# A change to a kernel

A Trainium2 kernel in raw Bass. Each change is traced through the code before it is run; then its result is given, and at the end why.

## The inputs

From the reference program:

~~~python
kernel_name = 'mk_gnn_preln_d2_gnn_r8_5acd78'
~~~

The reference program's inputs, by name, type and shape:

~~~text
x: float32 [12500, 64]
src: int32 [212500]
dst: int32 [212500]
edge_attr_16: float32 [212500, 16]
edge_type_8: int32 [212500]
L0_gnn_edge_matrix: float32 [8, 4096]
L0_gnn_w_ih: float32 [192, 64]
L0_gnn_w_hh: float32 [192, 64]
L0_gnn_b_ih: float32 [192]
L0_gnn_b_hh: float32 [192]
L1_gnn_W_att1: float32 [144, 144]
L1_gnn_b_att1: float32 [144]
L1_gnn_W_att2: float32 [1, 144]
L1_gnn_b_att2: float32 [1]
L1_gnn_W_lin: float32 [64, 64]
L1_gnn_b_lin: float32 [64]
L1_gnn_W_ih: float32 [192, 64]
L1_gnn_b_ih: float32 [192]
L1_gnn_W_hh: float32 [192, 64]
L1_gnn_b_hh: float32 [192]
~~~

## The kernel

This version passes the check below. Parts that the changes do not touch are left out, as marked.

~~~python
import concourse.bass as bass
from concourse import mybir
from contextlib import ExitStack
P = 128
N_NODES = 12500
N_EDGES = 212500
HID = 64
ATTR = 16
TYPES = 8
GATES = 3 * HID
H1 = 2 * HID + ATTR
BANK = 512
N_WIN = -(-N_NODES // P)
NW = 4 * -(-N_WIN // 4)
# ... lines 15 to 18 left out
TILES = SLOTS // P
# ... lines 20 to 23 left out
NS = 4
BODY = GV * NS
VISITS = BODY * -(-(-(-N_EDGES // P) + N_WIN - 1) // BODY)
LOOPS = VISITS // BODY
CS = 6
# ... lines 29 to 37 left out
REC0 = 2
# ... lines 39 to 43 left out
PARTS = 3
PW = PARTS * H1 // 2
# ... lines 46 to 48 left out
BIAS = BIAS0 + HID + GATES + HID
# ... lines 50 to 53 left out
EPS = 1.0e-5
# ... lines 55 to 60 left out
STREAMS = 4
HALVES = 2
R_STEP = HALVES * 4 + 1
STREAM_TILES = TILES // (STREAMS * HALVES)
RANK_LOOPS = STREAM_TILES // NS
G_LOOPS = NW // 4
G_PAIRS = 10
PAIR_LOOPS = NW // 2 // G_PAIRS
H_SLOTS = 5
# ... lines 70 to 75 stand in the diff
        self.eng, self.sem = eng, sem
        self.base = self.k = self.i = self.per = 0
    def body(self, i, per):
        if not self.per:
            self.base += self.k
        self.i, self.per, self.k = i, per, 0
    def end_body(self):
        assert self.k == self.per, (self.k, self.per)
        self.k = 0
    def end_loop(self, n):
        self.base += n * self.per
        self.i = self.per = self.k = 0
# ... lines 88 to 93 left out
    def link(self, ins):
        self.need(self.do(ins))
def first(i):
    return isinstance(i, int) and i == 0
def build(nc, x, src, dst, attr, etype, edge_matrix, w_ih0, w_hh0, b_ih0, b_hh0,
          w_att1, b_att1, w_att2, b_att2, w_lin, b_lin, w_ih1, b_ih1, w_hh1, b_hh1, out):
    f32, i32, bf16, u16 = mybir.dt.float32, mybir.dt.int32, mybir.dt.bfloat16, mybir.dt.uint16
    ALU = mybir.AluOpType
    ACT = mybir.ActivationFunctionType
    AX = mybir.AxisListType
    ENG = mybir.EngineType
    ds = bass.ds
# ... lines 106 to 108 left out
    def sem(name):
        return ctx.enter_context(nc.semaphore(name))
# ... lines 111 to 121 left out
    with ctx:
# ... lines 123 to 126 left out
        p_d = dram("src_part", [P, NW * PW])
        xs_d = dram("x_kept", [P, NW * HID])
        h_d = dram("h_kept", [P, NW * HID])
        h0T_d = dram("h0_turned", [HID, NW * P])
        hT_d = dram("h_turned", [HID, NW * P])
        rows_d = dram("rows_by_src", [SLOTS, ROW])
        sorted_d = dram("edges_by_dst", [SLOTS, SORT_ROW])
        wide = sb("wide", [P, max(NW * (HID + H1), N_WIN * PW)])
        xs = wide[:, 0:NW * HID].rearrange("p (w k) -> p w k", k=HID)
# ... lines 136 to 147 left out
        RING = 8700
        ring = sb("ring", [P, RING])
        ident = sb("ident", [P, P])
        iota = sb("iota", [P, P])
        ones = sb("ones", [P, P])
# ... lines 153 to 155 left out
        small = sb("small", [P, 512])
        zeros = sb("zeros", [P, 3 * ATTR])
        AT = sb("AT", [P, TYPES * HID])
        wst0 = sb("wst0", [P, HID + GATES])
# ... lines 160 to 162 left out
        wab = sb("wab", [P, 2 * H1])
# ... lines 164 to 172 left out
        eps_t = sb("eps_t", [P, 1])
# ... lines 174 to 186 left out
        seed = sb("seed", [P, HALVES * STREAMS, P])
        dbc = sb("dbc", [P, P])
        unsorted = sb("unsorted", [1, 1], i32)
        before = sb("before", [P, 1], i32)
        out_of_order = sb("out_of_order", [P, 1])
        at = [0]
        def part(t, n, limit):
            at[0] += n
            assert at[0] <= limit, at[0]
            return t[:, at[0] - n:at[0]]
# ... lines 197 to 208 left out
        src_T = scan
        swin_T = part(big, COLS // 2, NW * H1).bitcast(bf16)
        q_tab = big.rearrange("p (w j) -> p w j", j=H1)
# ... lines 212 to 233 left out
        h0m = ring[:, 6780:6780 + H_SLOTS * 2 * P].rearrange("p (s u n) -> p s u n", s=H_SLOTS, u=2)
        at[0] = 0
# ... lines 236 to 244 left out
        place_T = ring[:, 5100:5100 + TILES]
        at[0] = 0
# ... lines 247 to 254 left out
        at[0] = 0
# ... lines 256 to 264 left out
        C_zero, C_step = part(ring, GV, RING), part(ring, GV, RING)
        C_mn = part(ring, 1 + CS * GV, RING)
        at[0] = 0
        C_V = groups(h[:, :, :].rearrange("p w k -> p (w k)"), CS, ROW, NW * HID)
# ... lines 269 to 279 stand in the diff
        G_t = pairs(2 * HID)
        G_n, G_u, G_v, G_d, G_e = (pairs(HID) for _ in range(5))
        G_c = pairs(2 * HID)
        hm = big[:, 0:NW * P].rearrange("p (w n) -> p w n", n=P)
        has = part(ring, NW, RING)
# ... lines 285 to 287 left out
        bank = [banks[:, j * BANK:(j + 1) * BANK] for j in range(8)]
# ... lines 289 to 291 left out
        def by_window(j):
            return banks[:, j * BANK:(j + 2) * BANK].rearrange("p (u n) -> p u n", u=2)
        def two(b, k):
            return b[:, 0:2 * k].rearrange("p (u k) -> p u k", u=2)
        block = ctx.enter_context(nc.Block())
        own = {e: sem(f"{e}_step") for e in ("dve", "pool")}
        turns = {e: sem(f"{e}_turns") for e in ("dve", "pool", "pe", "act")}
        w_split, w_out, w_back, at_sub = sem("w_split"), sem("w_out"), sem("w_back"), sem("at_sub")
        r_T, r_c = sem("r_T"), sem("r_c")
        a_idx, s_is, s_kl, s_seed = sem("a_idx"), sem("s_is"), sem("s_kl"), sem("s_seed")
# ... lines 302 to 308 stand in the diff
        s_flagp, s_flag = sem("s_flagp"), sem("s_flag")
        d_step, d_attr, d_ready, d_sc, d_free, d_sent, d_back, d_ids = (
            sem(f"d_{k}") for k in ("step", "attr", "ready", "sc", "free", "sent", "back", "ids"))
        t_st, t_keep, a_g = sems("t_st", 2), sems("t_keep", 2), sems("a_g", NS)
# ... lines 313 to 323 stand in the diff
        b_pad, b_padout, b_sent = sem("b_pad"), sem("b_padout"), sem("b_sent")
        c_add, c_mn, c_N, c_kl, c_S, c_St, c_STc, c_pre, c_sp, c_pt, c_pc, c_MKt, c_df, c_cr, c_mg, c_d, c_p, c_W, c_ag, c_acc = (
            sem(f"c_{k}") for k in ("add", "mn", "N", "kl", "S", "St", "STc", "pre", "sp", "pt", "pc", "MKt", "df", "cr", "mg", "d", "p", "W", "ag", "acc"))
        c_raw, c_s, c_mm = sem("c_raw"), sem("c_s"), sem("c_mm")
# ... lines 328 to 335 stand in the diff
        N_CINIT = 8
        X_LOADS = [16, 32] + [0] * (CS - 2)
        H0_LOADS = [X_LOADS[j] + (16 * (NW // 2 // H_SLOTS) if j < H_SLOTS else 0) for j in range(CS)]
        C_LOADS = [H0_LOADS[j] + 16 * GV * C_LOOPS for j in range(CS)]
        def turn(eng, name):
            eng.sem_inc(turns[name], 1)
# ... lines 342 to 381 left out
        def run_ticks(eng, tick, depth, ch=None, per=0, ns=NS, loops=LOOPS):
            def body(i, slots, alive):
                for s in slots:
                    tick(i, s, {k: ((s - k) % ns, i if s >= k else i - 1) for k in range(depth) if alive(s, k)})
            def straight(i, slots, alive):
                body(i, slots, alive)
                if ch:
                    ch.base, ch.k = ch.base + ch.k, 0
            straight(0, range(ns), lambda s, k: s >= k)
            straight(1, range(ns), lambda s, k: True)
            if ch:
                ch.base -= 2 * per
            with eng.Fori(2, loops) as i:
                if ch:
                    ch.body(i, per)
                body(i, range(ns), lambda s, k: True)
                if ch:
                    ch.end_body()
            if ch:
                ch.end_loop(loops)
            straight(loops, range(depth - 1), lambda s, k: s < k)
        def written_out(tick, depth, n):
            for k in range(n + depth - 1):
                tick(k, {d: k - d for d in range(depth) if 0 <= k - d < n})
        def loop(eng, n, body, start=0):
            if start == 0:
                body(0)
                start = 1
            with eng.Fori(start, n) as i:
                body(i)
        def after(eng, s, t, j, back=0, slots=NS, incs=1):
# ... lines 413 to 415 left out
        def after_c(eng, s, t, j, back=0, incs=1):
            after(eng, s, t, j, back, CS, incs)
        def after_g(eng, s, t, j, back=0, incs=1):
            after(eng, s, t, j, back, G_PAIRS, incs)
        def after2(eng, s, t, j, back=0, incs=1):
            after(eng, s, t, j, back, 2, incs)
        @block.sync
        def _(sp):
# ... lines 424 to 476 left out
            def load_blocks(i):
                for j in range(2):
                    if not first(i):
                        sp.wait_ge(at_T, i * 2 * PARTS)
                    sp.dma_start(A_at[:, j, :].rearrange("p (t k) -> p t k", k=ATTR),
                                 at_src[ds(i * 2 + j, 1)].rearrange("a p t k -> (a p) t k")).then_inc(at_in[j], 16)
# ... lines 483 to 511 stand in the diff
                for s in range(NS):
                    r = regs(ENG.SP, wfirst, i * NS + s, TILES - GV, 1)
                    if not first(i):
                        sp.wait_ge(b_sc[s], 16 * GV * i)
                    sp.dma_start(B_at[:, s, :, :], attrT_t[ds(r[0], GV), :, :].rearrange("t k p -> k t p")).then_inc(b_in[s], 16)
            for k in range(EARLY):
                loop(sp, 4 * (k + 1), load_attrT, 4 * k)
                if k == 0:
                    sp.wait_ge(kept, 32)
                    for s in range(2):
                        sp.wait_ge(p_st[s], 32 * G_LOOPS)
                c = slice(k * NW * HID // EARLY, (k + 1) * NW * HID // EARLY)
                sp.dma_start(wide[:, c], p_d[:, c]).then_inc(p_back, 16)
            loop(sp, LOOPS, load_attrT, 4 * EARLY)
            sp.wait_ge(b_sent, 1)
            sp.wait_ge(b_padout, 32)
            sp.dma_start(wide[:, NW * HID:N_WIN * PW], p_d[:, NW * HID:N_WIN * PW]).then_inc(p_back, 16)
            sp.wait_ge(s_vtab, 2)
            def load_rows(i):
                for s in range(CS):
                    r = regs(ENG.SP, wtile, i * C_BODY + s * GV, TILES - 1)
                    after_c(sp, c_W, s, i, CS)
                    for u in range(GV):
                        sp.dma_start(C_V[:, s, u, :], tile_of(rows_t, r[u])).then_inc(c_in[s], 16)
            loop(sp, C_LOOPS, load_rows)
            n_w = 2 * G_PAIRS
            def back(c):
                sp.dma_start(hm[0:HID, c * n_w:(c + 1) * n_w, :].rearrange("p w n -> p (w n)"), hT_d[:, c * n_w * P:(c + 1) * n_w * P]).then_inc(c_in[c], 16)
                sp.dma_start(wide[:, c * n_w * HID:(c + 1) * n_w * HID], xs_d[:, c * n_w * HID:(c + 1) * n_w * HID]).then_inc(c_in[c], 16)
            def h_back(c):
                sp.dma_start(h[:, c * n_w:(c + 1) * n_w, :].rearrange("p w k -> p (w k)"), h_d[:, c * n_w * HID:(c + 1) * n_w * HID]).then_inc(c_in[c], 16)
# ... lines 543 to 548 left out
            for c in range(2, PAIR_LOOPS):
                back(c)
# ... lines 551 to 557 stand in the diff
            sp.wait_ge(s_final, 16 * (PAIR_LOOPS + 1))
        @block.gpsimd
        def _(pool):
# ... lines 561 to 563 left out
            g.memset(ones[:, :], 1.0).then_inc(s_const, 1)
            ch.link(g.memset(ident[:, :], 0.0))
            g.memset(eps_t[:, :], EPS).then_inc(s_const, 1)
# ... lines 567 to 599 left out
            def gather(i):
                for b in range(KEPT // GV):
# ... lines 602 to 607 left out
                    turn(pool, "pool")
                    for u in range(GV):
                        g.indirect_dma_start(
# ... lines 611 to 623 stand in the diff
                    after(pool, b_row, s, i, incs=2)
                    after(pool, b_pos, s, i, incs=2)
                    turn(pool, "pool")
# ... lines 627 to 692 left out
        def _(act):
# ... lines 694 to 703 left out
            for j, (_, n, _, outs) in enumerate(turned):
                for (lo, hi), to in outs:
                    a.copy(to, bank[j // 4][lo:hi, (j % 4) * P:(j % 4) * P + n]).then_inc(s_wcopied, 1)
# ... lines 707 to 713 stand in the diff
                for m in range(0, BLOCKS, 4):
                    c = min(4, BLOCKS - m)
                    last = a.copy(to[:, m:m + c, :], four(bank[4 + m // 4], P)[:, 0:c])
                last.then_inc(r_c, 1)
            std(1, slice(0, FIRST_W))
# ... lines 719 to 742 left out
            def pick(i, k=None):
                for s in range(NS):
# ... lines 745 to 749 left out
                    if k is not None and s < PARTS:
                        for j in range(2):
                            act.wait_ge(at_T, k * 2 * PARTS + 2 * s + j + 1)
                            if not first(k):
                                act.wait_ge(at_st[j * PARTS + s], 16 * k)
                            a.copy(A_atT[:, j, s, :], bank[6 + j][:, 0:P]).then_inc(at_cp, 1)
                        c = [n for n, pair in enumerate(PAIRS) if pair[0] == s]
                        for j in range(2):
                            act.wait_ge(at_cp, k * 2 * PARTS + 2 * s + j + 1)
                            act.dma_start(at_dst[ds(k * 2 + j, 1), :, c[0]:c[-1] + 1, :].rearrange("b q c p -> (b q) c p"),
                                          A_atT[:, j, s, :].unsqueeze(1).to_broadcast([P, len(c), P])).then_inc(at_st[j * PARTS + s], 16)
            pick(0)
            pick(1, 0)
# ... lines 763 to 801 stand in the diff
                    after(act, b_DT, s, i)
                    after(act, b_hr, s, i, NS)
                    a.copy(B_DT[:, s, :, :], four(bank_b[s % 2], P)).then_inc(b_DTc, 1)
# ... lines 805 to 815 left out
            def tick(i, s, stages):
# ... lines 817 to 835 left out
                if 0 in stages:
                    after_c(act, c_St, s, i)
                    after_c(act, c_mm, s, i, CS)
                    a.activation(C_STb[:, s, :, :], four(bank_b[0], P), ACT.Identity, bias=ones[:, 0:1], scale=-1.0).then_inc(c_STc, 1)
                if 2 in stages:
# ... lines 841 to 843 left out
                    a.copy(C_PT[0:PARTS * GV, t % 2, :], bank_b[1][0:PARTS * GV, 0:P]).then_inc(c_pc, 1)
            run_ticks(act, tick, 5, None, 0, CS, C_LOOPS)
# ... lines 846 to 862 stand in the diff
            mm = nc.tensor.matmul
            tr = nc.tensor.transpose
            pe.wait_ge(s_const, N_CONST)
            pe.wait_ge(s_w, 16 * N_WDMA)
            for j, (t, n, end, _) in enumerate(turned):
                tr(bank[j // 4][0:end, (j % 4) * P:(j % 4) * P + n], t, ident[0:n, 0:n]).then_inc(s_wT, 1)
            pe.wait_ge(s_wcopied, WCOPIES)
            mm(bank[5][:, 0:GATES], raw_lin, whh1T[:, :], start=True, stop=True).then_inc(s_fold, 1)
            pe.wait_ge(s_h, 1)
# ... lines 872 to 969 left out
            def rest(i, s):
# ... lines 971 to 1002 left out
            with pe.Fori(COUNT_LOOPS, COUNT_LOOPS + RANK_LOOPS) as i:
                sums0(i, True, True)
            with pe.Fori(COUNT_LOOPS + RANK_LOOPS, TILE_LOOPS) as i:
                sums0(i, True)
            with pe.Fori(TILE_LOOPS, LOOPS) as i:
# ... lines 1008 to 1053 stand in the diff
                    after(pe, b_D, s, i)
                    after(pe, b_DTc, s, i, 2)
                    for u in range(GV):
                        last = tr(bank_b[s % 2][:, u * P:(u + 1) * P], B_D[:, s, u, :], ident_b[:, :])
# ... lines 1058 to 1130 left out
            run_ticks(pe, tick, 6, None, 0, CS, C_LOOPS)
            pe.wait_ge(n_ones, 1)
            def update1(k, stages):
# ... lines 1134 to 1156 stand in the diff
            v = nc.vector
            ch = Chain(dve, own["dve"])
# ... lines 1159 to 1161 left out
            v.memset(xs[:, N_WIN - 1:NW, :], 0.0).then_inc(s_padded, 1)
            v.memset(before[:, :], 0).then_inc(s_padded, 1)
            v.memset(raw_lin, 0.0).then_inc(s_padded, 1)
            v.memset(wab[HID:P, :], 0.0).then_inc(s_padded, 1)
            v.memset(AT[HID:P, :], 0.0).then_inc(s_padded, 1)
            v.memset(t_hT[HID:P, :, :, :], 0.0).then_inc(s_padded, 1)
            v.memset(wst0[0:HID, 0:HID], 0.0).then_inc(s_padded, 1)
            v.memset(wst0[HID:P, GATES:BIAS0], 0.0).then_inc(s_padded, 1)
# ... lines 1170 to 1192 stand in the diff
            dve.wait_ge(c_in[1], X_LOADS[1])
            normalise(2, slice(FIRST_W, NW))
            def count(c, ids, out, w):
                c.link(v.tensor_scalar(out, ids, iota[:, ds(w, 1)], None, ALU.is_equal, ALU.add, accum_out=cnt[:, ds(w, 1)]))
# ... lines 1197 to 1221 left out
            total = brow[:, 0:BIAS]
# ... lines 1223 to 1449 left out
            def candidate(j, t, gates, sT, sV):
                after_g(dve, sT, t, j)
                ch.link(v.scalar_tensor_tensor(G_u[:, t % 2, :, :], G_t[:, t % 2, :, 0:HID], 1.0, gates[:, :, GATES:4 * HID], ALU.add, ALU.mult))
                v.scalar_tensor_tensor(G_v[:, t % 2, :, :], G_u[:, t % 2, :, :], 0.5, gates[:, :, 0:HID], ALU.mult, ALU.add).then_inc(sV, 1)
            def mix(j, t, hid, sN):
                after_g(dve, sN, t, j)
# ... lines 1456 to 1494 stand in the diff
                for s in range(NS):
                    r = regs(ENG.DVE, wtile, i * BODY + s * GV, TILES - 1)
                    kl = kl_all[:, ds(i * BODY + s * GV, GV)]
                    after(dve, b_DT, s, i, NS)
                    v.tensor_tensor(B_D[:, s, :, :], iota_b[:, :].unsqueeze(1).to_broadcast([P, GV, P]),
# ... lines 1500 to 1505 left out
                    ch.link(v.scalar_tensor_tensor(B_sh[:, s, :], B_rec[:, s, :, 1], -BIG, B_in[:, s, :], ALU.add, ALU.mult))
                    if not first(i):
                        dve.wait_ge(b_sc[s], 16 * GV * i)
                    v.tensor_copy(B_row[:, s, :, ROW_SRC], B_rec[:, s, :, 0]).then_inc(b_pos, 1)
                    v.tensor_scalar(B_pos[:, s, :], B_sh[:, s, :], BIG, None, ALU.add).then_inc(b_pos, 1)
                ch.end_body()
            dve.wait_ge(b_pad, 3)
            for s in range(2):
                dve.wait_ge(p_st[s], 32 * G_LOOPS)
            loop(dve, LOOPS, rows)
            ch.end_loop(LOOPS)
            dve.wait_ge(b_sent, 1)
            visit_table(1)
            v.memset(acc[:, :, :], 0.0).then_inc(c_init, 1)
            v.memset(sel, 0.0).then_inc(c_init, 1)
            dve.wait_ge(c_init, 2)
            v.tensor_copy(sel[0:PARTS * GV, :].rearrange("p (u n) -> p u n", u=GV),
                          sel_a[:, :].unsqueeze(2).to_broadcast([PARTS * GV, GV, P])).then_inc(c_init, 1)
            v.memset(C_PT, 0.0).then_inc(c_init, 1)
            v.memset(wbase_all[:, 0:1], -float(P)).then_inc(c_init, 1)
# ... lines 1526 to 1602 left out
            v.reciprocal(rden, tmp_w).then_inc(n_ones, 1)
            dve.wait_ge(n_ones, 1)
# ... lines 1605 to 1624 stand in the diff
        'L1_gnn_W_lin', 'L1_gnn_b_lin', 'L1_gnn_W_ih', 'L1_gnn_b_ih', 'L1_gnn_W_hh', 'L1_gnn_b_hh']
_OUTS = [((12500, 64), 'float32')]
# ... lines 1627 to 1643 left out
~~~

## The check

Each version is built for the chip and then run in the instruction-level simulator with its race detector on. The run must end, and the outputs must be finite and agree with the reference within bounds. A version can fail by a data race, a semaphore race, a deadlock, NaN or inf, wrong values, a read of memory that it has not written, or a refusal by the build. The simulator fills memory that was never written with NaN and refuses most reads of bytes that still belong to an earlier tile.

## Change 1, to the kernel above

~~~diff
--- before.py
+++ after.py
@@ -70,6 +70,13 @@
 FIRST_W = 20
 T_PAIRS = NW // 2
 AT_SQRT, AT_FLAG, AT_COUNTS, AT_SORT, AT_TURN, AT_BOUND = 7, 13, 16, 19, (22, 24), (27, 30, 32)
+G_GROUP = 5
+N_GROUPS = NW // 2 // G_GROUP
+G_NORM = (G_GROUP + 1, G_GROUP + 2, G_GROUP + 3, G_GROUP + 4)
+G_LAG = 2 * G_GROUP + 1
+G_SLOTS = NW // 2 + G_LAG + 2
+G_STORE = G_LAG + 5
+RSQRT_BITS = 0x5f3759df
 ROWS_A = 16 * ((P - 1) // 16)
 class Chain:
     def __init__(self, eng, sem):
@@ -269,11 +276,11 @@
         spare = acc_flat
         at[0] = 0
         recs1 = part(spare, TILES * 2, NW * HID).rearrange("p (t k) -> p t k", k=2)
-        P_in = part(spare, 4 * HID, NW * HID).rearrange("p (s u k) -> p s u k", s=2, u=2)
-        P_hT = part(spare, 4 * P, NW * HID).rearrange("p (s u k) -> p s u k", s=2, u=2)
-        at[0] = 0
-        P_out = part(ring, 4 * PW, RING).bitcast(bf16).rearrange("p (s u a k) -> p s u a k", s=2, u=2, a=PARTS)
-        P_rest = part(ring, 4 * H1, RING).rearrange("p (s u k) -> p s u k", s=2, u=2)
+        P_hT = AT[:, :].rearrange("p (s u k) -> p s u k", s=2, u=2)
+        P_out = seed[:, :, :].rearrange("p j n -> p (j n)")[:, 0:4 * PW].bitcast(bf16).rearrange("p (s u a k) -> p s u a k", s=2, u=2, a=PARTS)
+        P_raw = ring[:, 2304:2304 + 4 * H1].rearrange("p (s u k) -> p s u k", s=2, u=2)
+        P_rest = ring[:, 8190:8190 + 2 * H1].rearrange("p (u k) -> p u k", u=2)
+        G_sq = ring[:, 3072:3072 + 4 * G_GROUP * HID].rearrange("p (b w k) -> p b w k", b=2, k=HID)
         at[0] = 0
         def pairs(n):
             return part(ring, 4 * n, RING).rearrange("p (s u n) -> p s u n", s=2, u=2)
@@ -302,7 +309,7 @@
         r_H, r_mm, r_pos = sem("r_H"), sem("r_mm"), sem("r_pos")
         s_const, s_padded, s_ids, s_w, s_attr = (sem(f"s_{k}") for k in ("const", "padded", "ids", "w", "attr"))
         s_wT, s_wcopied = sem("s_wT"), sem("s_wcopied")
-        s_var, s_std, s_h = sem("s_var"), sem("s_std"), sem("s_h")
+        s_var, s_std, s_h, s_sq = sem("s_var"), sem("s_std"), sem("s_h"), sem("s_sq")
         s_kA = sem("s_kA")
         s_iotav = sem("s_iotav")
         s_cnt, s_tot, s_cc, s_vsums, s_vcols, s_vtab = (sem(f"s_{k}") for k in ("cnt", "tot", "cc", "vsums", "vcols", "vtab"))
@@ -313,11 +320,11 @@
         b_in, b_sc, c_in = sems("b_in", NS), sems("b_sc", NS), sems("c_in", CS)
         at_in, at_st = sems("at_in", 2), sems("at_st", 2 * PARTS)
         at_T, at_cp, s_constb = sem("at_T"), sem("at_cp"), sem("s_constb")
-        p_h, p_ones, p_T, p_Tc, p_mm, p_q, p_p, p_back = (sem(f"p_{k}") for k in ("h", "ones", "T", "Tc", "mm", "q", "p", "back"))
+        p_ones, p_raw, p_T, p_Tc, p_mm, p_q, p_p, p_back = (sem(f"p_{k}") for k in ("ones", "raw", "T", "Tc", "mm", "q", "p", "back"))
         p_st = sems("p_st", 2)
         t_T, t_Tc, t_mm, t_cp = (sem(f"t_{k}") for k in ("T", "Tc", "mm", "cp"))
         s_bd, s_bp = sem("s_bd"), sem("s_bp")
-        n_in, s_fold = sem("g1_in"), sem("s_fold")
+        n_in, s_fold, s_dev = sem("g1_in"), sem("s_fold"), sem("s_dev")
         a_D, a_mm = sem("a_D"), sem("a_mm")
         a_acc, a_zero, a_done = sem("a_acc"), sem("a_zero"), sem("a_done")
         b_D, b_pos, b_DT, b_DTc, b_hr, b_row = (sem(f"b_{k}") for k in ("D", "pos", "DT", "DTc", "hr", "row"))
@@ -328,8 +335,7 @@
         kept = sem("kept")
         c_init, c_new, c_pen = sem("c_init"), sem("c_new"), sem("c_pen")
         g_T, g_Tc, g_mm, g_t, g_v, g_n, g_x = (sem(f"g0_{k}") for k in ("T", "Tc", "mm", "t", "v", "n", "x"))
-        n_c, n_T, n_Tc, n_mm, n_t, n_v, n_n, n_x = (
-            sem(f"g1_{k}") for k in ("c", "T", "Tc", "mm", "t", "v", "n", "x"))
+        n_c = sem("g1_c")
         n_ones, s_final = sem("n_ones"), sem("s_final")
         N_CONST = 8
         N_CONSTB = 11
@@ -483,29 +489,28 @@
             loop(sp, AT_LOOPS, load_blocks)
             for b in range(2):
                 sp.wait_ge(t_keep[b], 32 * (T_PAIRS // 2))
-            def load_h0T(i):
-                for t in range(G_PAIRS):
-                    if not (first(i) and t < H_SLOTS):
-                        sp.wait_ge(g_mm, i * G_PAIRS + t - H_SLOTS + 1)
-                    sp.dma_start(h0m[0:HID, t % H_SLOTS, :, :].rearrange("p u n -> p (u n)"),
-                                 h0T_d[:, ds((i * G_PAIRS + t) * 2 * P, 2 * P)]).then_inc(c_in[t % H_SLOTS], 16)
-            loop(sp, PAIR_LOOPS, load_h0T)
-            def store_p(i):
-                for s in range(2):
-                    after2(sp, p_p, s, i)
-                    sp.dma_start(p_d[:, ds((i * 2 + s) * 2 * PW, 2 * PW)],
-                                 P_out[:, s, :, :, :].rearrange("p u a k -> p (u a k)").bitcast(f32)).then_inc(p_st[s], 16)
-                    sp.dma_start(hT_d[:, ds((i * 2 + s) * 2 * P, 2 * P)],
-                                 P_hT[0:HID, s, :, :].rearrange("p u k -> p (u k)")).then_inc(p_st[s], 16)
-            sp.wait_ge(g_x, 2 * G_LOOPS)
-            sp.dma_start(xs_d[:, :], wide[:, 0:NW * HID]).then_inc(kept, 16)
-            sp.wait_ge(s_h, 3)
+            for k in range(NW // 2 + G_STORE):
+                if k < NW // 2:
+                    if k >= H_SLOTS:
+                        sp.wait_ge(g_mm, k - H_SLOTS + 1)
+                    sp.dma_start(h0m[0:HID, k % H_SLOTS, :, :].rearrange("p u n -> p (u n)"),
+                                 h0T_d[:, k * 2 * P:(k + 1) * 2 * P]).then_inc(c_in[k % H_SLOTS], 16)
+                j = k - G_STORE
+                if j >= 0:
+                    sp.wait_ge(p_p, j + 1)
+                    sp.dma_start(p_d[:, j * 2 * PW:(j + 1) * 2 * PW],
+                                 P_out[:, j % 2, :, :, :].rearrange("p u a k -> p (u a k)").bitcast(f32)).then_inc(p_st[j % 2], 16)
+                    sp.dma_start(hT_d[:, j * 2 * P:(j + 1) * 2 * P],
+                                 P_hT[0:HID, j % 2, :, :].rearrange("p u k -> p (u k)")).then_inc(p_st[j % 2], 16)
+                if j == NW // 2 - G_STORE:
+                    sp.wait_ge(g_x, NW // 2)
+                    sp.dma_start(xs_d[:, :], wide[:, 0:NW * HID]).then_inc(kept, 16)
+            sp.wait_ge(s_h, 2 + N_GROUPS)
             sp.dma_start(h_d[:, :], h[:, :, :].rearrange("p w k -> p (w k)")).then_inc(kept, 16)
             sp.wait_ge(b_pad, 3)
             sp.dma_start(rows_d[N_EDGES:N_EDGES + 3 * P, :].rearrange("(p a) k -> p (a k)", a=3),
                          padrows.rearrange("p a k -> p (a k)")).then_inc(b_padout, 16)
             sp.dma_start(rows_d[N_EDGES + 3 * P:SLOTS, :], padrows[0:N_PAD - 3 * P, 0, :]).then_inc(b_padout, 16)
-            loop(sp, G_LOOPS, store_p)
             for stored in at_st:
                 sp.wait_ge(stored, 16 * AT_LOOPS)
             def load_attrT(i):
@@ -551,7 +556,7 @@
                 h_back(c)
             x_out = out[0:whole, :].rearrange("(w p) f -> p w f", p=P)
             for c in range(PAIR_LOOPS):
-                sp.wait_ge(n_x, (c + 1) * G_PAIRS)
+                sp.wait_ge(g_x, NW // 2 + (c + 1) * G_PAIRS)
                 k = slice(c * n_w, min((c + 1) * n_w, N_WIN - 1))
                 sp.dma_start(x_out[:, k, :], xs[:, k, :]).then_inc(s_final, 16)
             sp.dma_start(out[whole:N_NODES, :], xs[0:LAST_NODES, N_WIN - 1, :]).then_inc(s_final, 16)
@@ -611,13 +616,18 @@
                             out=A_g[:, b * GV + u, :], out_offset=None, in_=table[:, :],
                             in_offset=bass.IndirectOffsetOnAxis(ap=A_idx[:, s, u:u + 1], axis=0)).then_inc(a_g[s], 16)
             loop(pool, TILES // KEPT, gather)
-            pool.wait_ge(s_h, 3)
-            def copy_h2(i):
-                for s in range(2):
-                    after2(pool, p_T, s, i, 2)
-                    turn(pool, "pool")
-                    g.tensor_copy(P_in[:, s, :, :], h[:, ds(i * 4 + s * 2, 2), :]).then_inc(p_h, 1)
-            loop(pool, G_LOOPS, copy_h2)
+            for j in range(NW // 2):
+                t = j % 2
+                po = [P_out[:, t, :, k, :] for k in range(PARTS)]
+                pool.wait_ge(p_raw, j + 1)
+                if j >= 1:
+                    pool.wait_ge(p_p, j)
+                if j >= 2:
+                    pool.wait_ge(p_st[t], 32 * (j // 2))
+                ch.link(g.tensor_copy(po[0], P_raw[:, t, :, :]))
+                ch.link(g.tensor_tensor(P_rest, P_raw[:, t, :, :], po[0], ALU.subtract))
+                ch.link(g.tensor_copy(po[1], P_rest))
+                g.tensor_tensor(po[2], P_rest, po[1], ALU.subtract).then_inc(p_p, 1)
             pool.wait_ge(b_padout, 32)
             def send(i):
                 for s in range(NS):
@@ -707,7 +717,7 @@
             act.wait_ge(s_const, N_CONST)
             def std(k, w):
                 act.wait_ge(s_var, k)
-                a.activation(small[:, NW + w.start:NW + w.stop], small[:, w], ACT.Sqrt, bias=eps_t[:, :]).then_inc(s_std, 1)
+                a.activation(small[:, NW + w.start:NW + w.stop], small[:, w], ACT.Sqrt, bias=eps_t[:, :], scale=1.0 / HID).then_inc(s_std, 1)
             def copy_plane(k):
                 to = (src_T, idx_all)[k].rearrange("q (p j) -> q j p", j=BLOCKS)
                 act.wait_ge(r_T, k + 1)
@@ -763,39 +773,47 @@
             with act.Fori(2, AT_LOOPS) as i:
                 pick(i, i - 1)
             pick(None, AT_LOOPS - 1)
-            def update0(i, s, stages):
-                if 0 in stages:
-                    after_g(act, g_T, s, i)
-                    after_g(act, g_mm, s, i, H_SLOTS)
-                    a.copy(h0m[HID:P, s % H_SLOTS, :, :], two(bank[s % 2], P)[HID:P]).then_inc(g_Tc, 1)
-                if 2 in stages:
-                    t, j = stages[2]
-                    after_g(act, g_v, t, j)
-                    a.activation(G_n[:, t % 2, :, :], G_v[:, t % 2, :, :], ACT.Tanh).then_inc(g_n, 1)
-                if 1 in stages:
-                    t, j = stages[1]
-                    after_g(act, g_mm, t, j)
-                    after_g(act, g_x, t, j, 2)
-                    a.activation(G_t[:, t % 2, :, :], two(bank[2 + t % 2], 4 * HID)[:, :, HID:GATES], ACT.Tanh, scale=0.5).then_inc(g_t, 1)
-            run_ticks(act, update0, 3, None, 0, G_PAIRS, PAIR_LOOPS)
-            act.wait_ge(s_var, 3)
-            a.activation(small[:, NW:2 * NW], small[:, 0:NW], ACT.Sqrt, bias=eps_t[:, :]).then_inc(s_std, 1)
-            act.wait_ge(p_ones, 1)
-            act.wait_ge(r_pos, R_STEP * RANK_LOOPS)
-            a.copy(recs1[:, :, 0], src_T).then_inc(r_c, 1)
-            a.copy(recs1[:, :, 1], place_T).then_inc(r_c, 1)
-            act.wait_ge(r_c, 2 * REC0)
-            def tables1(i):
-                for s in range(2):
-                    after2(act, p_T, s, i)
-                    after2(act, p_mm, s, i, 2)
-                    if not first(i):
-                        act.wait_ge(p_st[s], 32 * i)
-                    a.copy(P_hT[0:HID, s, :, :], two(bank[s], P)[0:HID]).then_inc(p_Tc, 1)
-                for s in range(2):
-                    after2(act, p_mm, s, i)
-                    a.copy(q_tab[:, ds(i * 4 + s * 2, 2), :], two(bank[4 + s], H1)).then_inc(p_q, 1)
-            loop(act, G_LOOPS, tables1)
+            T = NW // 2
+            for k in range(G_SLOTS):
+                if k < T:
+                    act.wait_ge(g_T, k + 1)
+                    if k >= H_SLOTS:
+                        act.wait_ge(g_mm, k - H_SLOTS + 1)
+                    a.copy(h0m[HID:P, k % H_SLOTS, :, :], two(bank[k % 2], P)[HID:P]).then_inc(g_Tc, 1)
+                if 2 <= k < T + 2:
+                    act.wait_ge(g_v, k - 1)
+                    a.activation(G_n[:, k % 2, :, :], G_v[:, k % 2, :, :], ACT.Tanh).then_inc(g_n, 1)
+                if 1 <= k < T + 1:
+                    j = k - 1
+                    act.wait_ge(g_mm, j + 1)
+                    if j >= 2:
+                        act.wait_ge(g_x, j - 1)
+                    a.activation(G_t[:, j % 2, :, :], two(bank[2 + j % 2], 4 * HID)[:, :, HID:GATES], ACT.Tanh, scale=0.5).then_inc(g_t, 1)
+                if k == T + 1:
+                    act.wait_ge(r_pos, R_STEP * RANK_LOOPS)
+                    a.copy(recs1[:, :, 0], src_T).then_inc(r_c, 1)
+                    a.copy(recs1[:, :, 1], place_T).then_inc(r_c, 1)
+                    act.wait_ge(r_c, 2 * REC0)
+                g, step = divmod(k - G_NORM[1], G_GROUP)
+                if 0 <= g < N_GROUPS and step == 0:
+                    act.wait_ge(s_dev, g + 1)
+                    if g >= 2:
+                        act.wait_ge(s_var, 2 + g - 1)
+                    a.activation(G_sq[:, g % 2, :, :], h[:, 2 * g * G_GROUP:2 * (g + 1) * G_GROUP, :], ACT.Square).then_inc(s_sq, 1)
+                j = k - G_LAG
+                if 0 <= j < T:
+                    act.wait_ge(p_T, j + 1)
+                    if j >= 2:
+                        act.wait_ge(p_mm, j - 1)
+                        act.wait_ge(p_st[j % 2], 32 * (j // 2))
+                    a.copy(P_hT[0:HID, j % 2, :, :], two(bank[4], P)[0:HID]).then_inc(p_Tc, 1)
+                j = k - G_LAG - 1
+                if 0 <= j < T:
+                    act.wait_ge(p_mm, j + 1)
+                    if j >= 2:
+                        act.wait_ge(p_p, j - 1)
+                    a.copy(q_tab[:, 2 * j:2 * j + 2, :], by_window(5)[:, :, H1:2 * H1]).then_inc(p_q, 1)
+                    a.copy(P_raw[:, j % 2, :, :], by_window(5)[:, :, 0:H1]).then_inc(p_raw, 1)
             act.wait_ge(b_pad, 3)
             def rows(i, s, stages):
                 if 0 in stages:
@@ -846,17 +864,17 @@
             act.wait_ge(n_ones, 1)
             def update1(i, s, stages):
                 if 0 in stages:
-                    after_g(act, n_T, s, i)
-                    a.copy(hm[HID:P, ds((i * G_PAIRS + s) * 2, 2), :], two(bank[s % 2], P)[HID:P]).then_inc(n_Tc, 1)
+                    after_g(act, g_T, s, i + PAIR_LOOPS)
+                    a.copy(hm[HID:P, ds((i * G_PAIRS + s) * 2, 2), :], two(bank[s % 2], P)[HID:P]).then_inc(g_Tc, 1)
                 if 2 in stages:
                     t, j = stages[2]
-                    after_g(act, n_v, t, j)
-                    a.activation(G_n[:, t % 2, :, :], G_v[:, t % 2, :, :], ACT.Tanh).then_inc(n_n, 1)
+                    after_g(act, g_v, t, j + PAIR_LOOPS)
+                    a.activation(G_n[:, t % 2, :, :], G_v[:, t % 2, :, :], ACT.Tanh).then_inc(g_n, 1)
                 if 1 in stages:
                     t, j = stages[1]
-                    after_g(act, n_mm, t, j)
-                    after_g(act, n_x, t, j, 2)
-                    a.activation(G_t[:, t % 2, :, :], by_window(2 + 2 * (t % 2))[:, :, HID:GATES], ACT.Tanh, scale=0.5).then_inc(n_t, 1)
+                    after_g(act, g_mm, t, j + PAIR_LOOPS)
+                    after_g(act, g_x, t, j + PAIR_LOOPS, 2)
+                    a.activation(G_t[:, t % 2, :, :], by_window(2 + 2 * (t % 2))[:, :, HID:GATES], ACT.Tanh, scale=0.5).then_inc(g_t, 1)
             run_ticks(act, update1, 3, None, 0, G_PAIRS, PAIR_LOOPS)
         @block.tensor
         def _(pe):
@@ -1008,46 +1026,45 @@
                 sums0(i)
             pe.wait_ge(a_done, 1)
             pe.wait_ge(w_back, 16 * (1 + PARTS))
-            def update0(k, stages):
-                if 0 in stages:
+            T = NW // 2
+            pe.wait_ge(p_ones, 1)
+            for k in range(G_SLOTS):
+                if k < T:
                     if k >= 2:
                         pe.wait_ge(g_Tc, k - 1)
                     for u in range(2):
                         w = (2 * k + u) * (HID + 1)
                         last = tr(bank[k % 2][:, u * P:(u + 1) * P], acc_mem[:, w:w + 2 * HID], ident[:, :])
                     last.then_inc(g_T, 1)
-                if 1 in stages:
-                    k = stages[1]
-                    pe.wait_ge(g_Tc, k + 1)
-                    pe.wait_ge(c_in[k % H_SLOTS], X_LOADS[k % H_SLOTS] + 16 * (k // H_SLOTS + 1))
-                    if k >= 2:
-                        pe.wait_ge(g_x, k - 1)
+                j = k - 1
+                if 0 <= j < T:
+                    pe.wait_ge(g_Tc, j + 1)
+                    pe.wait_ge(c_in[j % H_SLOTS], X_LOADS[j % H_SLOTS] + 16 * (j // H_SLOTS + 1))
+                    if j >= 2:
+                        pe.wait_ge(g_x, j - 1)
                     for u in range(2):
-                        b = bank[2 + k % 2][:, u * 4 * HID:(u + 1) * 4 * HID]
+                        b = bank[2 + j % 2][:, u * 4 * HID:(u + 1) * 4 * HID]
                         mm(b, ones_b[:, :], bias3[:, 0:BIAS0], start=True, stop=False)
-                        last = mm(b, h0m[:, k % H_SLOTS, u, :], wst0[:, :], start=False, stop=True)
+                        last = mm(b, h0m[:, j % H_SLOTS, u, :], wst0[:, :], start=False, stop=True)
                     last.then_inc(g_mm, 1)
-            written_out(update0, 2, NW // 2)
-            pe.wait_ge(p_ones, 1)
-            def tables1(i):
-                for s in range(2):
-                    after2(pe, p_Tc, s, i, 2)
-                    after2(pe, p_h, s, i)
-                    turn(pe, "pe")
+                j = k - G_LAG
+                if 0 <= j < T:
+                    pe.wait_ge(s_h, 2 + j // G_GROUP + 1)
+                    if j >= 1:
+                        pe.wait_ge(p_Tc, j)
                     for u in range(2):
-                        last = tr(bank[s][0:HID, u * P:(u + 1) * P], P_in[:, s, u, :], ident[:, :])
+                        last = tr(bank[4][0:HID, u * P:(u + 1) * P], h[:, 2 * j + u, :], ident[:, :])
                     last.then_inc(p_T, 1)
-                for s in range(2):
-                    after2(pe, p_Tc, s, i)
-                    after2(pe, p_q, s, i, 2)
-                    after2(pe, p_p, s, i, 2)
+                j = k - G_LAG - 1
+                if 0 <= j < T:
+                    pe.wait_ge(p_Tc, j + 1)
+                    if j >= 1:
+                        pe.wait_ge(p_raw, j)
                     for u in range(2):
-                        mm(bank[2 + s][:, u * H1:(u + 1) * H1], P_hT[:, s, u, :], wab[:, 0:H1], start=True, stop=True)
-                        last = mm(bank[4 + s][:, u * H1:(u + 1) * H1], P_hT[:, s, u, :], wab[:, H1:2 * H1], start=True, stop=True)
+                        last = mm(bank[5 + u][:, 0:2 * H1], P_hT[:, j % 2, u, :], wab[:, :], start=True, stop=True)
                     last.then_inc(p_mm, 1)
-            loop(pe, G_LOOPS, tables1)
-            pe.wait_ge(p_q, 2 * G_LOOPS)
-            pe.wait_ge(p_p, 2 * G_LOOPS)
+            pe.wait_ge(p_q, NW // 2)
+            pe.wait_ge(p_p, NW // 2)
             pe.wait_ge(w_back, 16 * (1 + PARTS))
             def rows(i, s, stages):
                 if 0 in stages:
@@ -1134,23 +1151,23 @@
                 if 0 in stages:
                     pe.wait_ge(n_c, k + 1)
                     if k >= 2:
-                        pe.wait_ge(n_Tc, k - 1)
+                        pe.wait_ge(g_Tc, NW // 2 + k - 1)
                     for u in range(2):
                         last = tr(bank[k % 2][:, u * P:(u + 1) * P], G_c[:, k % 2, u, :], ident[:, :])
-                    last.then_inc(n_T, 1)
+                    last.then_inc(g_T, 1)
                 if 1 in stages:
                     k = stages[1]
                     if k % G_PAIRS == 0:
                         c = k // G_PAIRS
                         pe.wait_ge(c_in[c], C_LOADS[c] + 48)
-                    pe.wait_ge(n_Tc, k + 1)
+                    pe.wait_ge(g_Tc, NW // 2 + k + 1)
                     if k >= 2:
-                        pe.wait_ge(n_x, k - 1)
+                        pe.wait_ge(g_x, NW // 2 + k - 1)
                     for u in range(2):
                         b = bank[2 + 2 * (k % 2) + u]
                         mm(b[:, 0:BIAS - BIAS0], ones_b[:, :], bias3[:, BIAS0:BIAS], start=True, stop=False)
                         last = mm(b[:, 0:BIAS - BIAS0], hm[:, 2 * k + u, :], wst1[:, :], start=False, stop=True)
-                    last.then_inc(n_mm, 1)
+                    last.then_inc(g_mm, 1)
             written_out(update1, 2, NW // 2)
         @block.vector
         def _(dve):
@@ -1170,23 +1187,24 @@
             v.memset(wst1[0:HID, GATES:BIAS0 + HID], 0.0).then_inc(s_padded, 1)
             v.memset(wst1[HID:P, 0:HID], 0.0).then_inc(s_padded, 1)
             v.memset(bias3[:, :], 0.0).then_inc(s_padded, 1)
+            def per_row(t, n):
+                return t.unsqueeze(2).to_broadcast([P, n, HID])
+            def deviations(w, total, n):
+                ch.link(v.scalar_tensor_tensor(h[:, w, :], per_row(total, n), -1.0 / HID, xs[:, w, :], ALU.mult, ALU.add))
+            def scaled(w, std, n):
+                ch.link(v.reciprocal(std, std))
+                v.scalar_tensor_tensor(h[:, w, :], h[:, w, :], 0.0, per_row(std, n), ALU.max, ALU.mult).then_inc(s_h, 1)
             def normalise(k, w):
                 n = w.stop - w.start
                 flat = slice(w.start * HID, w.stop * HID)
                 sq = acc_flat[:, flat].rearrange("p (w k) -> p w k", k=HID)
                 var, std, mean = (small[:, j * NW + w.start:j * NW + w.stop] for j in range(3))
-                def bc(t):
-                    return t.unsqueeze(2).to_broadcast([P, n, HID])
                 ch.link(v.tensor_reduce(mean, xs[:, w, :], AX.X, ALU.add))
-                ch.link(v.tensor_scalar(mean, mean, 1.0 / HID, None, ALU.mult))
-                ch.link(v.tensor_tensor(h[:, w, :], xs[:, w, :], bc(mean), ALU.subtract))
+                deviations(w, mean, n)
                 ch.link(v.tensor_tensor(sq, h[:, w, :], h[:, w, :], ALU.mult))
-                ch.link(v.tensor_reduce(var, sq, AX.X, ALU.add))
-                v.tensor_scalar(var, var, 1.0 / HID, None, ALU.mult).then_inc(s_var, 1)
+                v.tensor_reduce(var, sq, AX.X, ALU.add).then_inc(s_var, 1)
                 dve.wait_ge(s_std, k)
-                ch.link(v.reciprocal(std, std))
-                ch.link(v.tensor_tensor(h[:, w, :], h[:, w, :], bc(std), ALU.mult))
-                v.tensor_scalar(h[:, w, :], h[:, w, :], 0.0, None, ALU.max).then_inc(s_h, 1)
+                scaled(w, std, n)
             dve.wait_ge(c_in[0], X_LOADS[0])
             normalise(1, slice(0, FIRST_W))
             dve.wait_ge(s_padded, N_PADDED)
@@ -1456,39 +1474,51 @@
                 ch.link(v.tensor_tensor(G_d[:, t % 2, :, :], hid, G_n[:, t % 2, :, :], ALU.subtract))
                 ch.link(v.scalar_tensor_tensor(G_e[:, t % 2, :, :], G_t[:, t % 2, :, HID:2 * HID], 1.0, G_d[:, t % 2, :, :], ALU.add, ALU.mult))
                 ch.link(v.scalar_tensor_tensor(G_d[:, t % 2, :, :], G_e[:, t % 2, :, :], 0.5, G_n[:, t % 2, :, :], ALU.mult, ALU.add))
-            def update0(i, s, stages):
-                if 1 in stages:
-                    t, j = stages[1]
-                    w = ds((j * G_PAIRS + t) * 2, 2)
-                    mix(j, t, h[:, w, :], g_n)
-                    v.tensor_tensor(xs[:, w, :], xs[:, w, :], G_d[:, t % 2, :, :], ALU.add).then_inc(g_x, 1)
-                if 0 in stages:
-                    candidate(i, s, two(bank[2 + s % 2], 4 * HID), g_t, g_v)
-            run_ticks(dve, update0, 2, ch, G_PAIRS * 4, G_PAIRS, PAIR_LOOPS)
-            dve.wait_ge(g_x, 2 * G_LOOPS)
-            normalise(3, slice(0, NW))
-            dve.wait_ge(s_h, 3)
-            ch.link(v.memset(P_hT[HID:P, :, :, :], 0.0))
             v.memset(P_hT[HID:HID + 1, :, :, :], 1.0).then_inc(p_ones, 1)
+            def norm_group(g, step):
+                n = 2 * G_GROUP
+                w = slice(g * n, (g + 1) * n)
+                var, std, total = (small[:, j * NW + w.start:j * NW + w.stop] for j in range(3))
+                if step == 0:
+                    ch.link(v.tensor_reduce(total, xs[:, w, :], AX.X, ALU.add))
+                    v.scalar_tensor_tensor(h[:, w, :], per_row(total, n), -1.0 / HID, xs[:, w, :], ALU.mult, ALU.add).then_inc(s_dev, 1)
+                if step == 2:
+                    dve.wait_ge(s_sq, g + 1)
+                    v.tensor_reduce(var, G_sq[:, g % 2, :, :], AX.X, ALU.add).then_inc(s_var, 1)
+                    dve.wait_ge(s_var, 2 + g + 1)
+                    ch.link(v.tensor_scalar(var, var, 1.0 / HID, EPS, ALU.mult, ALU.add))
+                    ch.link(v.tensor_scalar(std.bitcast(i32), var.bitcast(i32), 1, None, ALU.arith_shift_right))
+                    ch.link(v.tensor_scalar(std.bitcast(i32), std.bitcast(i32), -1.0, float(RSQRT_BITS), ALU.mult, ALU.add))
+                    for turn_no in range(3):
+                        ch.link(v.scalar_tensor_tensor(total, std, -0.5, var, ALU.mult, ALU.mult))
+                        ch.link(v.tensor_tensor(total, total, std, ALU.mult))
+                        m = v.scalar_tensor_tensor(std, total, 1.5, std, ALU.add, ALU.mult)
+                        if turn_no < 2:
+                            ch.link(m)
+                    m.then_inc(s_std, 1)
+                if step == 3:
+                    dve.wait_ge(s_std, 2 + g + 1)
+                    v.scalar_tensor_tensor(h[:, w, :], h[:, w, :], 0.0, per_row(std, n), ALU.max, ALU.mult).then_inc(s_h, 1)
+            T = NW // 2
+            for k in range(G_SLOTS):
+                if 1 <= k < T + 1:
+                    j = k - 1
+                    w = slice(2 * j, 2 * j + 2)
+                    mix(j // G_PAIRS, j % G_PAIRS, h[:, w, :], g_n)
+                    v.tensor_tensor(xs[:, w, :], xs[:, w, :], G_d[:, j % 2, :, :], ALU.add).then_inc(g_x, 1)
+                if k < T:
+                    candidate(k // G_PAIRS, k % G_PAIRS, two(bank[2 + k % 2], 4 * HID), g_t, g_v)
+                for step, lag in enumerate(G_NORM):
+                    g, rest = divmod(k - lag, G_GROUP)
+                    if 0 <= g < N_GROUPS and rest == 0:
+                        if step == 0:
+                            dve.wait_ge(g_x, (g + 1) * G_GROUP)
+                        norm_group(g, step)
             dve.wait_ge(r_c, 2 * REC0)
             v.memset(B_row[:, :, :, ROW_ONE:ROW], 1.0).then_inc(b_pad, 1)
             v.memset(padrows, 0.0).then_inc(b_pad, 1)
             dve.wait_ge(b_pad, 2)
             v.memset(padrows[:, :, ROW_SRC], float(PAD_KEY)).then_inc(b_pad, 1)
-            def tables1(i):
-                ch.body(i, 2 * 3)
-                for s in range(2):
-                    after2(dve, p_mm, s, i)
-                    if not first(i):
-                        dve.wait_ge(p_st[s], 32 * i)
-                    po = [P_out[:, s, :, k, :] for k in range(PARTS)]
-                    ch.link(v.tensor_copy(po[0], two(bank[2 + s], H1)))
-                    ch.link(v.tensor_tensor(P_rest[:, s, :, :], two(bank[2 + s], H1), po[0], ALU.subtract))
-                    ch.link(v.tensor_copy(po[1], P_rest[:, s, :, :]))
-                    v.tensor_tensor(po[2], P_rest[:, s, :, :], po[1], ALU.subtract).then_inc(p_p, 1)
-                ch.end_body()
-            loop(dve, G_LOOPS, tables1)
-            ch.end_loop(G_LOOPS)
             dve.wait_ge(s_constb, N_CONSTB)
             def rows(i):
                 ch.body(i, (3 + GV) * NS)
@@ -1605,20 +1635,20 @@
             def update1(i, s, stages):
                 if 0 in stages:
                     w = ds((i * G_PAIRS + s) * 2, 2)
-                    after_g(dve, n_T, s, i, 2)
+                    after_g(dve, g_T, s, i + PAIR_LOOPS, 2)
                     v.tensor_tensor(G_c[:, s % 2, :, HID:], acc[:, w, 0:HID], rden[:, w].unsqueeze(2).to_broadcast([P, 2, HID]),
                                     ALU.mult).then_inc(n_c, 1)
                 if 3 in stages:
                     t, j = stages[3]
                     w = ds((j * G_PAIRS + t) * 2, 2)
-                    mix(j, t, by_window(2 + 2 * (t % 2))[:, :, 4 * HID:5 * HID], n_n)
+                    mix(j + PAIR_LOOPS, t, by_window(2 + 2 * (t % 2))[:, :, 4 * HID:5 * HID], g_n)
                     after_g(dve, n_in, t, j)
                     ch.link(v.tensor_tensor(G_e[:, t % 2, :, :], G_d[:, t % 2, :, :], h[:, w, :], ALU.subtract))
                     ch.link(v.tensor_tensor(G_d[:, t % 2, :, :], G_e[:, t % 2, :, :], has[:, w].unsqueeze(2).to_broadcast([P, 2, HID]), ALU.mult))
-                    v.tensor_tensor(xs[:, w, :], xs[:, w, :], G_d[:, t % 2, :, :], ALU.add).then_inc(n_x, 1)
+                    v.tensor_tensor(xs[:, w, :], xs[:, w, :], G_d[:, t % 2, :, :], ALU.add).then_inc(g_x, 1)
                 if 2 in stages:
                     t, j = stages[2]
-                    candidate(j, t, by_window(2 + 2 * (t % 2)), n_t, n_v)
+                    candidate(j + PAIR_LOOPS, t, by_window(2 + 2 * (t % 2)), g_t, g_v)
             run_ticks(dve, update1, 4, ch, G_PAIRS * 6, G_PAIRS, PAIR_LOOPS)
 _INS = ['x', 'src', 'dst', 'edge_attr_16', 'edge_type_8', 'L0_gnn_edge_matrix', 'L0_gnn_w_ih', 'L0_gnn_w_hh',
         'L0_gnn_b_ih', 'L0_gnn_b_hh', 'L1_gnn_W_att1', 'L1_gnn_b_att1', 'L1_gnn_W_att2', 'L1_gnn_b_att2',
~~~

### Trace

Step 1. The hunks, in order.
- Constants: G_GROUP=5. NW = 4*ceil(98/4) = 100, so T = 50 and N_GROUPS = 10. G_NORM = (6,7,8,9), G_LAG = 11, G_SLOTS = 63, G_STORE = 16.
- Buffers: P_hT moves to AT, P_out to seed, P_raw/P_rest/G_sq to ring; P_in goes.
- Semaphores: s_sq, s_dev, p_raw are new; p_h and the n_* family except n_c, n_in, n_ones go; g_* serve both layers.
- SP: h0T loads, stores of p_d/hT_d and the xs_d store share one loop of 66 trips; output waits move to g_x.
- Pool: the three-way bf16 split replaces copy_h2.
- ACT: std gets scale=1/HID; update0, Square, P_hT, q_tab and P_raw copies share one loop; update1 is renamed.
- PE: tr and matmul for layer 0 and the tables share one loop on banks 0-6; update1 is renamed.
- DVE: normalise is refactored, norm_group uses a bit-trick reciprocal root, tables1 goes, update1 is renamed.

Step 2. Spaces. pairs() takes 512 + 5*256 + 512 = 2304 columns. P_raw takes 2304 to 2880 (H1 = 144), G_sq 3072 to 4352, place_T starts at 5100, h0m is 6780 to 8060, and P_rest is 8190 to 8478, under RING = 8700. P_hT needs 4*128 = 512 columns and AT has 8*64 = 512. P_out needs 4*PW = 864 of seed's 1024 columns. All fit without overlap among the printed names live here.

Step 3. Do the old readers of AT and seed finish first? PE reaches the new loop after `pe.wait_ge(a_done, 1)`, with its earlier sums in its own order. The DVE code just before the ones memset is left out, so that edge cannot be settled here. Pool first writes P_out after `p_raw` 1, which descends from PE's new loop, so the seed side has a chain.

Step 4. DVE, first trips. Slot 0: candidate(0) waits g_t. ACT gives g_t for pair j in slot j+1 and g_n for pair j in slot j+2. DVE slot k mixes pair k-1, so it needs the first parts of ACT slot k+1. PE slot k issues the matmul of k-1, which needs g_Tc k (ACT slot k-1) and g_x k-2 (DVE slot k-2). This core pipeline turns without a cycle.

Step 5. Norm groups. For g, DVE slot 5g+6 sets s_dev, ACT slot 5g+7 squares, DVE 5g+8 sets s_var and s_std, DVE 5g+9 sets s_h. ACT's Square comes after the g_n and g_t parts of its slot, which DVE slot 5g+6 needs, so that closes. PE's first transpose of group g is slot 5g+11, behind `s_h, 2 + j // G_GROUP + 1`. G_sq reuse waits `s_var, 2 + g - 1`, the reduce of g-2.

Step 6. Bit trick operands: the shift is a bit operation on int32. The following multiply-add runs in fp32, exact only below 2^24, so the seed loses its low bits. Three Newton turns repair that: total = -0.5*std*var*std, then std*(total+1.5). G_sq, var and std are in SBUF. No value fault appears.

Step 7. Banks 4, 5, 6. The transpose into bank 4 for j waits `p_Tc, j`. The matmul into banks 5 and 6 waits `p_raw, j`; the p_raw copy follows the p_q copy on ACT, whose queue is strict FIFO, so both readers precede it. Output is 288 fp32 per bank, below 512. Pool touches P_raw, P_out and P_rest only, all SBUF.

Step 8. Table stage against SP, a middle trip. ACT slot k handles j = k-11 and waits `act.wait_ge(p_st[j % 2], 32 * (j // 2))`. Each store pair adds 32 to p_st[j%2], so this asks for the store of j-2. SP issues that store in its trip j-2+16 = j+14. For j = 20: ACT slot 31 needs SP trip 34. SP trip 34 first waits g_mm >= 34-5+1 = 30, the matmul of pair 29, PE slot 30. It also waits p_p 19, fed by ACT slot 30. Both lie behind ACT slot 31, so the middle runs.

Step 9. Does the xs_d store in the same SP queue break this? The lines are `if j == NW // 2 - G_STORE:` then `sp.wait_ge(g_x, NW // 2)`. The constant is 50 - 16 = 34, so it fires in SP trip k = 50, after the store of j = 34. SP stays there until g_x reaches 50. Stores 35, 36 and later come in trips 51, 52 and on.

Step 10. When does g_x reach 50? The only layer-0 increment is DVE's, one per slot 1 to 50; the 50th is pair 49 in slot 50. mix(4, 9) waits g_n through after_g. The body of `after`, which that helper calls, is left out, but its printed uses and the replaced counts fit a wait for the t-th of 10 in round j, here the 50th. ACT gives g_n in slots 2 to 51, so the 50th comes in slot 51.

Step 11. Can ACT reach slot 51? Slot 47: j = 36 asks p_st[0] >= 32*18 = 576, the even stores 0 to 34, the last in trip 50 ahead of the wait; this passes. Slot 48: j = 37 asks p_st[1] >= 32*18 = 576. Odd stores 1 to 33 number 17, giving 544. The eighteenth is store 35, in SP trip 51, behind the g_x wait. ACT stops in slot 48 with g_n at 47.

Step 12. Could another increment of p_st rescue it? Later readers wait `p_st[s], 32 * G_LOOPS` = 800, which is exactly 25 stores of 32 per parity, so the printed stores are the whole supply. DVE stops in slot 48, where pair 47 wants the 48th g_n from ACT slot 49; g_x stands at 47, not 50. The ring is: SP waits for g_x 50, DVE for g_n, ACT for p_st[1] 576, and that store is behind SP's wait. The replaced code waited for all g_x before any store_p, but its ACT update0 had no p_st wait, so no ring existed there.

Step 13. Remaining places. update1 counts shift by PAIR_LOOPS rounds, 5*10 = 50, matching NW//2 on PE and on SP's output waits. C_LOADS are unchanged and each h0m slot still receives 10 loads.

Step 14. Weighing. The AT handover rests on unseen lines and is only possible. The ring among SP trip 50, ACT slot 48 and DVE slot 48 depends on counts alone and closes on every schedule. The forecast is a deadlock in the merged layer-0 loop.

Verdict before the run: it deadlocks (chance of passing: 4 in 100).

### Result

The version deadlocked.

~~~text
DeadlockException: Deadlock detected!
simulate(): machine quiescent with 22 timeline(s) still parked — deadlock:
  core 0 I-10206: parked on SemWait { wait: SyncWait { sync_type: semaphore, id: 184, ant_name: Some("p_Tc"), wait_mode: sem_ge_imm, wait_value: Some(38), wait_reg: None }, receive_overhead_ns: 29 }
  core 0 I-17414: parked on SemWait { wait: SyncWait { sync_type: semaphore, id: 246, ant_name: Some("g0_n"), wait_mode: sem_ge_imm, wait_value: Some(48), wait_reg: None }, receive_overhead_ns: 7 }
[cut]
~~~

## Trying a fix

Steps 9 to 12 found it. `g0_n` at 48 is DVE's slot 48. `p_Tc` at 38 is PE's slot 49, starved by ACT's slot 48. The `g_x` wait must follow store 37, which ACT's slot 50 needs; following the last store supplies that.

~~~diff
--- before.py
+++ after.py
@@ -503,5 +503,5 @@
                     sp.dma_start(hT_d[:, j * 2 * P:(j + 1) * 2 * P],
                                  P_hT[0:HID, j % 2, :, :].rearrange("p u k -> p (u k)")).then_inc(p_st[j % 2], 16)
-                if j == NW // 2 - G_STORE:
+                if j == NW // 2 - 1:
                     sp.wait_ge(g_x, NW // 2)
                     sp.dma_start(xs_d[:, :], wide[:, 0:NW * HID]).then_inc(kept, 16)
~~~

No store now stands behind the `g_x` wait. ACT slot k needs SP trip k + 3, which needs only ACT slot k - 1, so the ring is open through trip 65. `kept` still gets both increments before its wait for 32, and `xs` stays unwritten until then. No count or space changes. The remaining risk is a fault the deadlock hid, above all the reuse of `AT` and `seed`, whose earlier readers are partly in left-out lines. Chance of passing: 82 in 100.

The patched version passed the check.

The run confirms that the ring is gone and that the deadlock hid no fault the check sees. That includes the reuse of `AT` and `seed`, a risk taken from left-out lines; the patched version was not run on a chip. The patch cures the fault. The stores of `xs_d`, `h_d` and the pad rows still stand behind the `g_x` wait; what no longer stands there is any store of a pair, the kind that raises `p_st`. The patch issues the `xs_d` store after the stores of pairs 38 to 49, although by the counts the wait could stand right after store 37.

## Why change 1 failed

The rule comes from the code: SP is one in-order queue, and a queue parked on a wait issues nothing behind it. Before the change SP also waited for every `g_x` ahead of `store_p`, but ACT's `update0` held no `p_st` wait, so layer 0 could end without a store. A chip would be harmed too, since the Trainium skill's page on debugging hangs names unsatisfiable semaphore waits as a cause of hangs.

The trace in hindsight. The forecast of a deadlock was right. Step 11 decided it, and steps 9, 10 and 12 supply the rest of the ring. Step 10 rested on the left-out body of `after`, and the result supports its reading of the count. Step 3 left open the AT handover before the ones memset, which also rests on left-out lines. The patched version keeps those lines and passed, so the check found no race there. The trace did not name PE's park on `p_Tc`, which follows from ACT's stop in slot 48.

To carry over. When a one-off wait for a loop's final count is merged into an in-order queue among other work, check at that trip whether the producers of that count need anything that is still behind the wait, such as a store that frees a buffer. Write out the last trips with numbers, because here the middle trips ran cleanly.
